# A change to a kernel

A Trainium2 kernel in raw Bass. Each change is traced through the code before it is run; then its result is given, and at the end why.

## The inputs

From the reference program:

~~~python
kernel_name = 'mk_adaln_d1_jaxref_r8_610ca8'
~~~

The reference program's inputs, by name, type and shape:

~~~text
L0_attn_hidden_states: float32 [1, 1024, 512]
L0_attn_scales_q: float32 [4, 4096]
L0_attn_scales_k: float32 [4, 1024]
L0_attn_scales_v: float32 [4, 1024]
L0_attn_scales_o: float32 [32, 512]
L0_attn_qw_q: int32 [512, 4096]
L0_attn_qw_k: int32 [512, 1024]
L0_attn_qw_v: int32 [512, 1024]
L0_attn_qw_o: int32 [4096, 512]
L0_ffn_W_gate: float16 [1792, 512]
L0_ffn_W_up: float16 [1792, 512]
L0_ffn_W_down: float16 [512, 1792]
L0_c: float32 [1, 512]
L0_wmod: float32 [512, 3072]
~~~

## The kernel

This version passes the check below. Parts that the changes do not touch are left out, as marked.

~~~python
from contextlib import ExitStack
from concourse import mybir
ALU = mybir.AluOpType
ACT = mybir.ActivationFunctionType
AX = mybir.AxisListType
F32 = mybir.dt.float32
F32R = mybir.dt.float32r
BF16 = mybir.dt.bfloat16
F16 = mybir.dt.float16
I32 = mybir.dt.int32
P = 128
S, H = 1024, 512
NH, NKV, HD = 32, 8, 128
HPG = NH // NKV
M = 1792
KT = H // P
ST = S // P
QB = 512
NB = S // QB
TPB = QB // P
# ... lines 21 to 23 left out
JWK, JWV, JWQ, JWO = 0, 1, 2, 2 + HPG
SCALE = float(HD) ** -0.5
EPS = 1e-5
# ... lines 27 to 29 left out
def f32(ap):
    return ap.bitcast(F32)
class Allocator:
    def __init__(self, nc, ctx):
        self.nc, self.ctx = nc, ctx
    def sbuf(self, name, shape, dt=F32):
        return self.ctx.enter_context(self.nc.sbuf_tensor(name, shape, dt))
# ... lines 37 to 40 left out
    def psum(self, name, shape, dt=F32):
        return self.ctx.enter_context(self.nc.psum_tensor(name, shape, dt))
    def sem(self, name):
        return self.ctx.enter_context(self.nc.semaphore(name))
class Normalise:
    def __init__(self, al, tag, x, xn, z, shift, scale1, ident, hT_hi, hT_lo):
        self.x, self.xn, self.z, self.shift, self.scale1 = x, xn, z, shift, scale1
        self.ident, self.hT_hi, self.hT_lo = ident, hT_hi, hT_lo
# ... lines 49 to 52 left out
    def use(self, banks, columns=None):
        self.banks = banks
        if columns is not None:
            self.stats, self.mv, self.var, self.std, self.rstd, self.fix = columns
    def tokens_dve(self, dve, b):
        x, mv, var, std, rstd, fix = self.x, self.mv, self.var, self.std, self.rstd, self.fix
        tiles, half = range(b * TPB, (b + 1) * TPB), slice(b * TPB, (b + 1) * TPB)
        for i in tiles:
            dve.bn_stats(self.stats[:, i, :], x[:, i, :]).then_inc(self.stats_done, 1)
        for i in tiles:
            dve.wait_ge(self.stats_done, i + 1)
            dve.bn_aggr(mv[:, i, :], self.stats[:, i, :]).then_inc(self.aggr_done, 1)
        dve.wait_ge(self.aggr_done, (b + 1) * TPB)
        dve.tensor_scalar(var[:, half], mv[:, half, 1], EPS, None, ALU.add).then_inc(self.var_done, 1)
        step = 5 * b
        dve.wait_ge(self.std_done, b + 1)
        dve.reciprocal(rstd[:, half], std[:, half]).then_inc(self.rstd_done, 1)
        dve.wait_ge(self.rstd_done, step + 1)
        dve.tensor_tensor(fix[:, half], rstd[:, half], rstd[:, half], ALU.mult).then_inc(self.rstd_done, 1)
        dve.wait_ge(self.rstd_done, step + 2)
        dve.tensor_tensor(fix[:, half], fix[:, half], var[:, half], ALU.mult).then_inc(self.rstd_done, 1)
        dve.wait_ge(self.rstd_done, step + 3)
        dve.tensor_scalar(fix[:, half], fix[:, half], -0.5, 1.5, ALU.mult, ALU.add).then_inc(self.rstd_done, 1)
        dve.wait_ge(self.rstd_done, step + 4)
        dve.tensor_tensor(rstd[:, half], rstd[:, half], fix[:, half], ALU.mult).then_inc(self.rstd_done, 1)
        dve.wait_ge(self.rstd_done, step + 5)
        for i in tiles:
            dve.tensor_scalar(self.xn[:, i, :], x[:, i, :], mv[:, i, 0:1], rstd[:, i:i + 1],
                              ALU.subtract, ALU.mult).then_inc(self.xn_done, 1)
    def root_act(self, act, b):
        half = slice(b * TPB, (b + 1) * TPB)
        act.wait_ge(self.var_done, b + 1)
        act.activation(self.std[:, half], self.var[:, half], ACT.Sqrt).then_inc(self.std_done, 1)
    def piece_pe(self, pe, n):
        b, kt = n // KT, n % KT
        if kt == 0:
            pe.wait_ge(self.xn_done, (b + 1) * TPB)
        banks = len(self.banks)
        if n >= banks:
            pe.wait_ge(self.modulated, n - banks + 1)
        for t in range(TPB):
            mm = pe.transpose(self.banks[n % banks][:, t * P:(t + 1) * P],
                              self.xn[:, b * TPB + t, kt * P:(kt + 1) * P], self.ident[:, :])
        mm.then_inc(self.turned, 1)
    def piece_act(self, act, n):
        b, kt = n // KT, n % KT
        act.wait_ge(self.turned, n + 1)
        if n >= 2:
            act.wait_ge(self.lo_done, n - 1)
        act.activation(self.z[:, n % 2, :], self.banks[n % len(self.banks)], ACT.Identity,
                       bias=self.shift[:, kt:kt + 1], scale=self.scale1[:, kt:kt + 1]).then_inc(self.modulated, 1)
        act.wait_ge(self.modulated, n + 1)
        act.copy(self.hT_hi[:, kt, b * QB:(b + 1) * QB], self.z[:, n % 2, :]).then_inc(self.hi_done, 1)
    def piece_lo(self, eng, n):
        b, kt = n // KT, n % KT
        c = slice(b * QB, (b + 1) * QB)
        eng.wait_ge(self.hi_done, n + 1)
        eng.tensor_tensor(self.hT_lo[:, kt, c], self.z[:, n % 2, :], f32(self.hT_hi[:, kt, c]),
                          ALU.subtract).then_inc(self.lo_done, 1)
def chunks_of(n):
    b, t = n // (HPG * TPB), n % TPB
    first = n if b == 0 else HPG * TPB + 2 * (n - HPG * TPB)
# ... lines 115 to 125 left out
def attention_phase(nc, hT_hi, hT_lo, acc, ident, masks, kT_hi, kT_lo, pT_hi, pT_lo, x, z2, norm2, gates, mod_cols, raw,
# ... lines 127 to 130 left out
    with ctx:
        al = Allocator(nc, ctx)
        sbuf, psum, sem = al.sbuf, al.psum, al.sem
        cosT, sinT = sbuf("cosT", [P, S]), sbuf("sinT", [P, S])
        v_hi, v_lo = sbuf("v_hi", [P, ST, HD], F32R), sbuf("v_lo", [P, ST, HD], F32R)
        kv_parts = [al.sbuf_shared(n, [P, KT, HD], [P, H]) for n in ("wk_hi", "wk_lo", "wv_hi", "wv_lo")]
        q_parts = [[al.sbuf_shared(f"wq_{n}{h}", [P, KT, HD], [P, H]) for n in ("hi", "lo")] for h in range(HPG)]
        (wk_hi, wk_lo, wv_hi, wv_lo), kv_places = [x[0] for x in kv_parts], [x[1] for x in kv_parts]
        wq_hi, wq_lo = [x[0][0] for x in q_parts], [x[1][0] for x in q_parts]
# ... lines 140 to 144 left out
        qT_hi, qT_lo = sbuf("qT_hi", [P, 2, QB], F32R), sbuf("qT_lo", [P, 2, QB], F32R)
        swapped, roped = sbuf("swapped", [P, QB]), sbuf("roped", [P, QB])
        cosed, sined = gates[:, 0, :], gates[:, 1, :]
        probs = sbuf("probs", [P, 2, S])
        vT = probs[:, 0, :]
        roped_k = sbuf("roped_k", [P, NB, QB])
        (ctx_hi, w_shift), (ctx_lo, w_scale1) = (al.sbuf_shared(n, [P, HPG, QB]) for n in ("ctx_hi", "ctx_lo"))
        ctx_full = sbuf("ctx_full", [P, QB])
        r_spread = z2
        neg_max = sbuf("neg_max", [P, 2])
        mod_sign, mod_mag = sbuf("mod_sign", [P, 2 * KT]), sbuf("mod_mag", [P, 2 * KT])
        row_sum = sbuf("row_sum", [P, 2, TPB])
        row_recip = sbuf("row_recip", [P, 2, TPB])
        ps = psum("ps", [P, 8, 512])
# ... lines 159 to 182 stand in the diff
        gate_ready, gate_copied = sem("gate_ready"), sem("gate_copied")
        residual_scaled = [sem("residual_scaled_pool"), sem("residual_scaled_dve")]
        residual_added = [sem(f"residual_added{b}") for b in range(NB)]
        tables_loaded = sem("tables_loaded")
        w_loaded = [sem("w_loaded0"), sem("w_loaded1")]
        w_dequant, w_hi_done, w_lo_done = sem("w_dequant"), sem("w_hi_done"), sem("w_lo_done")
        k_proj, k_swapped, k_cos, k_sin, k_roped, k_hi_done, k_lo_done = (
            sem(n) for n in ("k_proj", "k_swapped", "k_cos", "k_sin", "k_roped", "k_hi_done", "k_lo_done"))
        v_proj, v_copied, v_turned, v_hi_done, v_lo_done = (
            sem(n) for n in ("v_proj", "v_copied", "v_turned", "v_hi_done", "v_lo_done"))
        q_proj, q_swapped, q_cos, q_sin, q_roped, q_hi_done, q_lo_done = (
            sem(n) for n in ("q_proj", "q_swapped", "q_cos", "q_sin", "q_roped", "q_hi_done", "q_lo_done"))
        scores_ready, min_ready, probs_ready = sem("scores_ready"), sem("min_ready"), sem("probs_ready")
        turn_ready, turn_hi, turn_lo = sem("turn_ready"), sem("turn_hi"), sem("turn_lo")
        recip_ready, r_turned, r_copied = sem("recip_ready"), sem("r_turned"), sem("r_copied")
        ctx_ready, ctx_scaled, ctx_hi_done, ctx_lo_done = (
            sem(n) for n in ("ctx_ready", "ctx_scaled", "ctx_hi_done", "ctx_lo_done"))
        out_ready, out_added = sem("out_ready"), sem("out_added")
# ... lines 201 to 209 left out
        def jobs_in(g, u, last):
            before = sum(len(x) for x in JOBS_IN[:u])
            jobs = []
            for i, k in enumerate(JOBS_IN[u]):
# ... lines 214 to 220 left out
        def out_tile(g, u, t, first):
            if u == 0:
                return None if first else (1, t, g * ST - TPB + t, CTX)
            if (u - OUT_AT, t) in OUT_SLOTS:
                i = OUT_SLOTS.index((u - OUT_AT, t))
                return 0, i, g * ST + i, PROJ
# ... lines 227 to 237 left out
        def w_parts(k):
            if k == JWK:
                hi, lo = wk_hi, wk_lo
            elif k == JWV:
                hi, lo = wv_hi, wv_lo
            elif k < JWO:
                hi, lo = wq_hi[k - JWQ], wq_lo[k - JWQ]
            else:
                return wo_hi[k - JWO][:, :], wo_lo[k - JWO][:, :]
            return hi[:, :, :].rearrange("p t n -> p (t n)"), lo[:, :, :].rearrange("p t n -> p (t n)")
# ... lines 248 to 253 left out
        def wait_bank(eng, g, kind, number):
            at = USES.index((kind, number))
            if at < 2 and g == 0:
                return
            before, k = USES[at - 2]
            gb = g if at >= 2 else g - 1
            if before == "T":
                eng.wait_ge(turn_lo, gb * CHUNKS + k + 1)
            else:
                eng.wait_ge(r_copied, gb * UNITS + k + 1)
        def chunk(bank, nj):
            return TURN[bank][:, 0:nj * P].rearrange("p (j q) -> p j q", q=P)
# ... lines 266 to 271 stand in the diff
            eng.wait_ge(scaled, count)
            eng.tensor_tensor(acc[:, i, :], acc[:, i, :], x[:, i, :], ALU.add).then_inc(done, 1)
        @block.sync
        def _(sp):
            def load_job(g, k, slot):
                sp.dma_start(w_int[:, slot, :], wjobs[g, k]).then_inc(w_loaded[slot], 16)
                sp.dma_start(w_scale[:, slot, :], sjobs[g, k].partition_broadcast(P)).then_inc(w_loaded[slot], 16)
            def load_x(b, loaded):
                sp.dma_start(x[:, b * TPB:(b + 1) * TPB, :],
                             x_dram[b * QB:(b + 1) * QB, :].rearrange("(t p) n -> p t n", p=P)).then_inc(loaded[b], 16)
            def load_mod2(j):
                col, places, _ = MOD2[j]
                for kt in range(KT):
                    sp.dma_start(places[kt][:, :], wmod_dram[kt * P:(kt + 1) * P, col * H:(col + 1) * H])\
# ... lines 286 to 294 stand in the diff
            load_x(1, x_loaded)
            for k in range(1, AHEAD):
                if k >= 2:
                    sp.wait_ge(w_dequant, k - 1)
                load_job(0, k, k % 2)
                if k == 1:
                    sp.dma_start(cosT[:, :], cos_dram).then_inc(tables_loaded, 16)
                    sp.dma_start(sinT[:, :], sin_dram).then_inc(tables_loaded, 16)
            for g, k, number, slot in all_jobs(0, False)[:2]:
                sp.wait_ge(w_dequant, number - 1)
                load_job(g, k, slot)
            def body(g, first, last):
# ... lines 307 to 309 left out
                for u in range(UNITS):
# ... lines 311 to 314 left out
                    if last and u in MOD2_LOAD:
                        j = MOD2_LOAD.index(u)
                        if j == 0:
                            sp.wait_ge(v_proj, NKV * NB)
                        elif j == 1:
                            sp.wait_ge(mod2_sums, KT)
                        else:
                            sp.wait_ge(q_proj, g * UNITS + HPG + 2 * (j - 1))
                        load_mod2(j)
                if last:
                    sp.wait_ge(ctx_ready, NKV * UNITS)
                    for b in range(NB):
# ... lines 327 to 332 left out
        def _(pool):
            pool.memset(ones[:, :], 1.0).then_inc(ones_ready, 1)
            def w_lo(number, k, slot):
                hi, lo = w_parts(k)
                pool.wait_ge(w_hi_done, number + 1)
                pool.tensor_tensor(lo, w_full[:, slot, :], f32(hi), ALU.subtract).then_inc(w_lo_done, 1)
            def q_add(unit):
                pool.wait_ge(q_sin, unit + 1)
                pool.tensor_tensor(roped[:, :], cosed, sined, ALU.add).then_inc(q_roped, 1)
            def ctx_lo_part(g, u):
# ... lines 343 to 354 stand in the diff
            pool.memset(f32(pT_lo[:, 7, 2 * P:3 * P]), 0.0).then_inc(ctx_lo_done, 1)
            for k in (4, 5):
                w_lo(k, k, k % 2)
            q_add(0)
            pool.memset(acc[:, :, :], 0.0).then_inc(out_added, 1)
            def body(g, first, last):
                for u in range(UNITS):
                    if not (last and u == UNITS - 1):
                        pool.wait_ge(q_lo_done, g * UNITS + u + 1)
                        q_add(g * UNITS + u + 1)
                    for w in range(UNITS):
                        if ctx_split_slot(w)[0] == u:
                            ctx_lo_part(g, w)
                    for _, k, number, slot in jobs_in(g, u, last):
                        w_lo(number, k, slot)
                ctx_lo_part(g, UNITS - 2)
                if last:
# ... lines 372 to 381 left out
                    pool.wait_ge(norm2.lo_done, 2)
                    for n in range(2, KT):
                        norm2.piece_lo(pool, n)
            over_groups(body)
        @block.scalar
        def _(act):
            def w_hi(number, k, slot):
                act.wait_ge(w_dequant, number + 1)
                act.copy(w_parts(k)[0], w_full[:, slot, :]).then_inc(w_hi_done, 1)
            def swap_halves(src):
                act.copy(swapped[0:64, :], src[64:128, :])
                return act.copy(swapped[64:128, :], src[0:64, :])
            def q_swap(unit, src):
                act.wait_ge(q_proj, unit + 1)
                swap_halves(src).then_inc(q_swapped, 1)
            def q_hi(unit, u):
                act.wait_ge(q_roped, unit + 1)
                act.copy(qT_hi[:, u % 2, :], roped[:, :]).then_inc(q_hi_done, 1)
            def turn(g, n):
                for c, j0, nj in chunks_of(n):
                    act.wait_ge(turn_ready, g * CHUNKS + c + 1)
                    act.copy(turned_parts(n, j0, nj)[0], chunk(bank_of("T", c), nj)).then_inc(turn_hi, 1)
            def r_copy(g, u):
# ... lines 405 to 407 left out
                act.copy(r_spread[:, u % 2, :], TURN[bank_of("R", u)]).then_inc(r_copied, 1)
            def ctx_hi_part(g, u):
# ... lines 410 to 412 left out
                act.copy(ctx_hi[:, u % HPG, :], ctx_full[:, :]).then_inc(ctx_hi_done, 1)
            def k_swap(g, half):
                act.wait_ge(k_proj, g * NB + half + 1)
                if half:
                    act.wait_ge(k_sin, g * NB + half)
                swap_halves(KEYS[half]).then_inc(k_swapped, 1)
            def k_hi(g, half):
                act.wait_ge(k_roped, g * NB + half + 1)
                act.copy(kT_hi[:, half * QB:(half + 1) * QB], roped_k[:, half, :]).then_inc(k_hi_done, 1)
            def v_copy(g, half):
                act.wait_ge(v_proj, g * NB + half + 1)
                act.copy(vT[:, half * QB:(half + 1) * QB], VALUES[half]).then_inc(v_copied, 1)
            def v_hi_part(g):
                act.wait_ge(v_turned, g + 1)
# ... lines 427 to 457 stand in the diff
                    width = (u // HPG * TPB + t + 1) * P
                    more = not (last and u == UNITS - 1)
                    if t == 0 and more:
                        q_swap(g * UNITS + u + 1, PROJ)
                    if n >= 2:
                        turn(g, n - 2)
                    if u and t == 2:
                        r_copy(g, u - 1)
                    act.wait_ge(min_ready, g * TILES + n + 1)
                    act.activation(probs[:, n % 2, 0:width], SCORES[n % 2][:, 0:width], ACT.Exp,
                                   bias=neg_max[:, n % 2:n % 2 + 1], scale=-1.0,
                                   accum_out=row_sum[:, u % 2, t:t + 1]).then_inc(probs_ready, 1)
                    if t == 1 and more:
                        q_hi(g * UNITS + u + 1, u + 1)
# ... lines 472 to 475 left out
                    if 2 <= t < 2 + len(jobs):
                        _, k, number, slot = jobs[t - 2]
                        w_hi(number, k, slot)
                ctx_hi_part(g, UNITS - 2)
                if not last:
                    k_swap(g + 1, 0)
                    k_swap(g + 1, 1)
                turn(g, TILES - 2)
                if not last:
                    k_hi(g + 1, 0)
                    v_copy(g + 1, 0)
                turn(g, TILES - 1)
                r_copy(g, UNITS - 1)
                if not last:
                    k_hi(g + 1, 1)
                    v_copy(g + 1, 1)
# ... lines 492 to 494 left out
                else:
                    for j in range(2):
                        act.wait_ge(gate_ready, j + 1)
                        act.copy(gates[:, j, :], GATE_ROWS[j]).then_inc(gate_copied, 1)
                    norm2.root_act(act, 0)
# ... lines 500 to 504 left out
        def _(dve):
            def dequant(g, k, number, slot, count):
                dve.wait_ge(w_loaded[slot], count * 32)
                if not (isinstance(number, int) and number < 2):
                    dve.wait_ge(w_lo_done, number - 1)
                dve.scalar_tensor_tensor(out=w_full[:, slot, :], in0=w_int[:, slot, :], scalar=-ZERO,
                                         in1=w_scale[:, slot, :], op0=ALU.add, op1=ALU.mult).then_inc(w_dequant, 1)
            def q_rope(unit, u, src, first=False):
                c = slice(u // HPG * QB, (u // HPG + 1) * QB)
                dve.wait_ge(q_swapped, unit + 1)
                if not first:
                    dve.wait_ge(q_roped, unit)
                dve.scalar_tensor_tensor(out=cosed, in0=src, scalar=-SCALE, in1=cosT[:, c],
                                         op0=ALU.mult, op1=ALU.mult).then_inc(q_cos, 1)
                dve.scalar_tensor_tensor(out=sined, in0=swapped[:, :], scalar=-SCALE, in1=sinT[:, c],
                                         op0=ALU.mult, op1=ALU.mult).then_inc(q_sin, 1)
            def q_lo_part(unit, u):
                dve.wait_ge(q_hi_done, unit + 1)
                dve.tensor_tensor(qT_lo[:, u % 2, :], roped[:, :], f32(qT_hi[:, u % 2, :]),
                                  ALU.subtract).then_inc(q_lo_done, 1)
            def k_rope(g, half):
# ... lines 526 to 528 left out
                dve.tensor_tensor(roped_k[:, half, :], KEYS[half], cosT[:, c], ALU.mult).then_inc(k_cos, 1)
                if not isinstance(g, int) or g:
                    dve.wait_ge(q_roped, g * UNITS + 1)
                dve.tensor_tensor(sined, swapped[:, :], sinT[:, c], ALU.mult).then_inc(k_sin, 1)
                dve.wait_ge(k_cos, i)
                dve.wait_ge(k_sin, i)
                dve.tensor_tensor(roped_k[:, half, :], roped_k[:, half, :], sined, ALU.add).then_inc(k_roped, 1)
                dve.wait_ge(k_roped, i)
            def k_lo_part(g, half):
                c = slice(half * QB, (half + 1) * QB)
                dve.wait_ge(k_hi_done, g * NB + half + 1)
                dve.tensor_tensor(kT_lo[:, c], roped_k[:, half, :], f32(kT_hi[:, c]),
                                  ALU.subtract).then_inc(k_lo_done, 1)
            def v_lo_part(g):
                dve.wait_ge(v_hi_done, g + 1)
                dve.tensor_tensor(v_lo[:, :, :].rearrange("p t d -> p (t d)"), VTURN,
                                  f32(v_hi[:, :, :].rearrange("p t d -> p (t d)")), ALU.subtract).then_inc(v_lo_done, 1)
            def turn(g, n):
                for c, j0, nj in chunks_of(n):
                    hi, lo = turned_parts(n, j0, nj)
                    dve.wait_ge(turn_hi, g * CHUNKS + c + 1)
                    dve.tensor_tensor(lo, chunk(bank_of("T", c), nj), f32(hi), ALU.subtract).then_inc(turn_lo, 1)
            def recip(g, u):
# ... lines 552 to 554 left out
                dve.reciprocal(row_recip[:, u % 2, :], row_sum[:, u % 2, :]).then_inc(recip_ready, 1)
            def ctx_scale(g, u):
# ... lines 557 to 559 left out
                dve.tensor_tensor(ctx_full[:, :], CTX, r_spread[:, u % 2, :], ALU.mult).then_inc(ctx_scaled, 1)
            def out_add(number, tile, src):
                dve.wait_ge(out_ready, number + 1)
                dve.tensor_tensor(acc[:, tile, :], src, acc[:, tile, :], ALU.add).then_inc(out_added, 1)
            def weigh(rows, kt, total, sums, count):
                if kt == 0:
                    dve.tensor_scalar(total, rows, c_silu[:, kt:kt + 1], None, ALU.mult).then_inc(sums, 1)
                else:
                    dve.wait_ge(sums, count)
                    dve.scalar_tensor_tensor(out=total, in0=rows, scalar=c_silu[:, kt:kt + 1], in1=total,
                                             op0=ALU.mult, op1=ALU.add).then_inc(sums, 1)
            def mod2_sum(j, kt):
                _, places, total = MOD2[j]
                dve.wait_ge(mod2_loaded[j], 16 * KT)
                weigh(places[kt][:, :], kt, total, mod2_sums, j * KT + kt)
            def mod2_columns():
                gates, rest = slice(0, 2 * KT), slice(2 * KT, 3 * KT)
                dve.wait_ge(mod2_ready, 1)
                dve.tensor_scalar(mod_sign[:, :], PROJ[:, gates], 0.0, 2.0, ALU.is_ge, ALU.mult).then_inc(mod2_steps, 1)
                dve.tensor_scalar(mod_mag[:, :], PROJ[:, gates], -1.0, None, ALU.mult).then_inc(mod2_steps, 1)
                dve.tensor_copy(mod_cols[:, rest], PROJ[:, rest]).then_inc(mod2_steps, 1)
                dve.tensor_scalar(mod_cols[:, 3 * KT:4 * KT], PROJ[:, 3 * KT:4 * KT], 1.0, None,
                                  ALU.add).then_inc(mod2_steps, 1)
                dve.wait_ge(mod2_steps, 4)
                dve.tensor_tensor(mod_mag[:, :], mod_mag[:, :], PROJ[:, gates], ALU.max).then_inc(mod2_steps, 1)
                dve.wait_ge(mod2_steps, 5)
                dve.tensor_scalar(mod_mag[:, :], mod_mag[:, :], 0.25, None, ALU.max).then_inc(mod2_steps, 1)
# ... lines 587 to 623 stand in the diff
                    u, t = n // TPB, n % TPB
                    width = (u // HPG * TPB + t + 1) * P
                    more = not (last and u == UNITS - 1)
                    if t == 0 and u:
                        recip(g, u - 1)
                    dve.wait_ge(scores_ready, g * TILES + n + 1)
                    dve.tensor_reduce(neg_max[:, n % 2:n % 2 + 1], SCORES[n % 2][:, 0:width], AX.X,
                                      ALU.min).then_inc(min_ready, 1)
                    if pending is not None:
                        b, i, number, bank = pending
                        if first and number == 0:
                            dve.wait_ge(out_added, 1)
                        out_add(number, b * TPB + i, bank)
                    pending = out_tile(g, u, t, first)
                    if t == 0 and more:
                        q_rope(g * UNITS + u + 1, (u + 1) % UNITS, PROJ)
                    if t == 2 and more:
                        q_lo_part(g * UNITS + u + 1, u + 1)
                    jobs = jobs_in(g, u, last)
                    if 1 <= t < 1 + len(jobs):
                        gj, k, number, slot = jobs[t - 1]
                        before = sum(len(x) for x in JOBS_IN[:u]) + t - 1
                        dequant(gj, k, number, slot, AHEAD // 2 + g * (JOBS // 2) + before // 2 + 1)
# ... lines 647 to 666 left out
                dve.tensor_tensor(ctx_lo[:, HPG - 1, :], ctx_full[:, :], f32(ctx_hi[:, HPG - 1, :]),
                                  ALU.subtract).then_inc(ctx_lo_done, 1)
# ... lines 669 to 691 left out
        def _(pe):
            def projected(out, w_hi, w_lo, b, tiles=range(KT)):
                c = slice(b * QB, (b + 1) * QB)
                for kt in tiles:
                    pe.matmul(out, w_hi[:, kt, :], hT_hi[:, kt, c], start=(kt == 0), stop=False)
                    pe.matmul(out, w_hi[:, kt, :], hT_lo[:, kt, c], start=False, stop=False)
                    mm = pe.matmul(out, w_lo[:, kt, :], hT_hi[:, kt, c], start=False, stop=(kt == KT - 1))
                return mm
            def scores(g, n):
# ... lines 701 to 705 left out
                if n == 0:
                    pe.wait_ge(k_lo_done, (g + 1) * NB)
# ... lines 708 to 717 left out
            def turn(g, n):
                pe.wait_ge(probs_ready, g * TILES + n + 1)
                for c, j0, nj in chunks_of(n):
# ... lines 721 to 724 left out
                    for j in range(nj):
                        mm = pe.transpose(TURN[bank_of("T", c)][:, j * P:(j + 1) * P],
                                          probs[:, n % 2, (j0 + j) * P:(j0 + j + 1) * P], ident[:, :])
                    mm.then_inc(turn_ready, 1)
            def turn_recips(g, u):
                pe.wait_ge(recip_ready, g * UNITS + u + 1)
                wait_bank(pe, g, "R", u)
                for t in range(TPB):
                    mm = pe.transpose(TURN[bank_of("R", u)][:, t * P:(t + 1) * P],
                                      row_recip[:, u % 2, t:t + 1].to_broadcast([P, P]), ident[:, :])
                mm.then_inc(r_turned, 1)
            def times_v(g, u, side):
# ... lines 737 to 743 left out
                c = slice(side * 2 * P, (side + 1) * 2 * P)
                tiles = b * TPB + 2 * side + 2
                for j in range(tiles):
                    at = j + TPB * (1 - b)
                    pe.matmul(CTX[:, c], v_hi[:, j, :], pT_hi[:, at, c], start=(j == 0), stop=False)
                    pe.matmul(CTX[:, c], v_hi[:, j, :], pT_lo[:, at, c], start=False, stop=False)
                    mm = pe.matmul(CTX[:, c], v_lo[:, j, :], pT_hi[:, at, c], start=False, stop=(j == tiles - 1))
                if side == 1:
                    mm.then_inc(ctx_ready, 1)
            def project_out(tt, out):
                q = slice(tt * P, (tt + 1) * P)
                for h in range(HPG):
                    pe.matmul(out, ctx_hi[:, h, q], wo_hi[h][:, :], start=(h == 0), stop=False)
                    pe.matmul(out, ctx_hi[:, h, q], wo_lo[h][:, :], start=False, stop=False)
                    mm = pe.matmul(out, ctx_lo[:, h, q], wo_hi[h][:, :], start=False, stop=(h == HPG - 1))
                mm.then_inc(out_ready, 1)
            def keys(g):
                for half in range(NB):
                    projected(KEYS[half], wk_hi, wk_lo, half).then_inc(k_proj, 1)
            def values(g, half):
                if half == 0 and not (isinstance(g, int) and g == 0):
                    pe.wait_ge(probs_ready, g * TILES)
                projected(VALUES[half], wv_hi, wv_lo, half).then_inc(v_proj, 1)
            def turn_values(g):
                pe.wait_ge(v_copied, (g + 1) * NB)
                for j in range(ST):
                    mm = pe.transpose(VTURN[:, j * P:(j + 1) * P], vT[:, j * P:(j + 1) * P], ident[:, :])
                mm.then_inc(v_turned, 1)
            def mod_columns(out, sums, ready):
                for j, rows in enumerate(sums):
                    for kt in range(KT):
# ... lines 775 to 798 stand in the diff
            pe.wait_ge(w_lo_done, AHEAD)
            pe.wait_ge(ctx_lo_done, 1)
            scores(0, 0)
            def output(g, u, t, first):
                tile = out_tile(g, u, t, first)
                if tile is not None:
                    b, i, number, bank = tile
                    if i == 0:
                        pe.wait_ge(ctx_lo_done, 1 + (g * UNITS + HPG if b == 0 else g * UNITS))
# ... lines 808 to 812 left out
            def queries(g, u, t, last):
                quarters = q_quarters(u, t, last)
                if quarters:
                    w = (u + 2) % UNITS
                    if quarters[0] == 0:
# ... lines 818 to 821 left out
                        if u + 2 >= UNITS:
                            k = JWQ + w % HPG
                            number = [x[2] for x in all_jobs(g, last) if x[1] == k][0]
                            pe.wait_ge(w_lo_done, number + 1)
                    mm = projected(PROJ, wq_hi[w % HPG], wq_lo[w % HPG], w // HPG, quarters)
                    if quarters[-1] == KT - 1:
                        mm.then_inc(q_proj, 1)
            def body(g, first, last):
# ... lines 830 to 863 left out
                else:
# ... lines 865 to 867 left out
                    for j in range(2):
                        for kt in range(KT):
                            col = mod_cols[:, j * KT + kt:j * KT + kt + 1]
                            mm = pe.matmul(GATE_ROWS[j][:, kt * P:(kt + 1) * P], col.to_broadcast([P, P]), ident[:, :],
                                           start=True, stop=True)
                        mm.then_inc(gate_ready, 1)
# ... lines 874 to 880 left out
def ffn_phase(nc, hT_hi, hT_lo, x, norm2, gate, raw, loaded, ffn_dram, out_dram):
    ctx = ExitStack()
    with ctx:
        al = Allocator(nc, ctx)
        sbuf, psum, sem = al.sbuf, al.psum, (lambda n: al.sem("ffn_" + n))
# ... lines 886 to 891 left out
        ps = psum("ffn_ps", [P, 8, 512])
        gu_cast, down_cast, gate_up, silued, product, hi_done, lo_done, down = (
# ... lines 894 to 898 left out
        def over_steps(eng, body, first=0, after=None):
# ... lines 900 to 974 left out
        def _(pe):
            for n in range(KT, NB * KT):
                norm2.piece_pe(pe, n)
            def project(b, i, s):
# ... lines 979 to 985 left out
                for a in range(2):
                    for kt in range(KT):
                        pe.matmul(ps[:, 2 * s + a, :], w_gu[s][:, a * KT + kt, :], hT_hi[:, kt, c],
                                  start=(kt == 0), stop=False)
                        mm = pe.matmul(ps[:, 2 * s + a, :], w_gu[s][:, a * KT + kt, :], hT_lo[:, kt, c],
                                       start=False, stop=(kt == KT - 1))
                mm.then_inc(gate_up, 1)
            def project_down(m, s, first=False, last=False):
                pe.wait_ge(lo_done, m + 1)
                for t in range(TPB):
                    q = slice(t * P, (t + 1) * P)
                    pe.matmul(ps[:, 4 + t, :], mid_hi[s][:, q], w_down[s][:, :], start=first, stop=False)
                    mm = pe.matmul(ps[:, 4 + t, :], mid_lo[s][:, q], w_down[s][:, :], start=False, stop=last)
                mm.then_inc(down, 1)
            def body(b, i, s):
# ... lines 1001 to 1004 left out
                first = isinstance(i, int) and i == 0
# ... lines 1006 to 1013 left out
def build(nc, x, wmod, c, wjobs, sjobs, ffn, cos, sin, ident_dram, masks_dram, r_scratch, out):
    ctx = ExitStack()
    with ctx:
        al = Allocator(nc, ctx)
        hT_hi, hT_lo = al.sbuf("hT_hi", [P, KT, S], F32R), al.sbuf("hT_lo", [P, KT, S], F32R)
        acc = al.sbuf("acc", [P, ST, H])
        ident = al.sbuf("ident", [P, P])
        masks = al.sbuf("masks", [P, 2, P], BF16)
        mod_cols = al.sbuf("mod_cols", [P, 4 * KT])
        gates, z2 = al.sbuf("gates", [P, 2, H]), al.sbuf("z2", [P, 2, QB])
# ... lines 1024 to 1078 left out
~~~

## The check

Each version is built for the chip and then run in the instruction-level simulator with its race detector on. The run must end, and the outputs must be finite and agree with the reference within bounds. A version can fail by a data race, a semaphore race, a deadlock, NaN or inf, wrong values, a read of memory that it has not written, or a refusal by the build. The simulator fills memory that was never written with NaN and refuses most reads of bytes that still belong to an earlier tile.

## Change 1, to the kernel above

~~~diff
--- before.py
+++ after.py
@@ -159,24 +159,29 @@
         SCORES = [ps[:, 0:2, :].rearrange("p a n -> p (a n)"), ps[:, 2:4, :].rearrange("p a n -> p (a n)")]
         TURN, CTX, PROJ = [ps[:, 4, :], ps[:, 5, :]], ps[:, 6, :], ps[:, 7, :]
         xn = acc
-        z = probs[:, 0, :].rearrange("p (a n) -> p a n", n=QB)
         mod1_rows = probs[:, 1, :].rearrange("p (a n) -> p a n", n=H)
         c_col, c_silu, ones = sbuf("c_col", [P, KT]), sbuf("c_silu", [P, KT]), sbuf("ones", [P, 1])
         mod1 = sbuf("mod1", [P, 2 * KT])
         columns = [sbuf("ln_" + n, [P, ST, k] if k else [P, ST])
                    for n, k in (("stats", 6), ("mv", 2), ("var", 0), ("std", 0), ("rstd", 0), ("fix", 0))]
-        norm = Normalise(al, "n1_", x, xn, z, mod1[:, 0:KT], mod1[:, KT:2 * KT], ident, hT_hi, hT_lo)
-        norm.use(TURN, columns)
+        ln_stats, ln_mv, ln_var, ln_std, ln_rstd, ln_fix = columns
+        PIECES = [TURN[0], TURN[1], ps[:, 1, :], ps[:, 3, :]]
+        PIECE_Z = [probs[:, 0, 0:QB], probs[:, 0, QB:S], z2[:, 0, :], z2[:, 1, :]]
         norm2.use(TURN, columns)
         MOD2 = [(2, kv_places, roped_k[:, 0, :]),
                 (5, kv_places, roped_k[:, 1, :]),
                 (3, q_places[0], w_scale[:, 0, :]),
                 (4, q_places[1], w_scale[:, 1, :])]
         MOD2_LOAD, MOD2_SUM = (0, 3, 4, 5), (2, 4, 6, 7)
-        c_loaded, consts_loaded, wmod_loaded = sem("c_loaded"), sem("consts_loaded"), sem("wmod_loaded")
+        c_loaded, consts_loaded = sem("c_loaded"), sem("consts_loaded")
+        shift_loaded, scale_loaded = sem("shift_loaded"), sem("scale_loaded")
+        n1_stats, n1_aggr, n1_var, n1_std, n1_rstd, n1_xn, n1_turned = (
+            sem("n1_" + n) for n in ("stats", "aggr", "var", "std", "rstd", "xn", "turned"))
+        n1_z, n1_hi, n1_lo_even, n1_lo_odd = (sem("n1_" + n) for n in ("z", "hi", "lo_even", "lo_odd"))
+        scale_sums, shift_scaled = sem("scale_sums"), sem("shift_scaled")
         x_loaded = [sem(f"x_loaded{b}") for b in range(NB)]
         silu_done, ones_ready = sem("silu_done"), sem("ones_ready")
-        mod1_sums, mod1_ready, mod1_copied = sem("mod1_sums"), sem("mod1_ready"), sem("mod1_copied")
+        shift_sums, mod1_ready, mod1_copied = sem("shift_sums"), sem("mod1_ready"), sem("mod1_copied")
         mod2_loaded = [sem(f"mod2_loaded{j}") for j in range(len(MOD2))]
         mod2_sums, mod2_ready, mod2_steps = sem("mod2_sums"), sem("mod2_ready"), sem("mod2_steps")
         x_again = [sem(f"x_again{b}") for b in range(NB)]
@@ -266,6 +271,12 @@
         KEYS, VALUES = [ps[:, 0, :], ps[:, 1, :]], [ps[:, 2, :], ps[:, 3, :]]
         GATE_ROWS = [PROJ, TURN[1]]
         VTURN = ps[:, 4:6, :].rearrange("p a n -> p (a n)")
+        def piece_at(n):
+            return n % KT, slice(n // KT * QB, (n // KT + 1) * QB)
+        def piece_lo(eng, n, done):
+            kt, c = piece_at(n)
+            eng.wait_ge(n1_hi, n + 1)
+            eng.tensor_tensor(hT_lo[:, kt, c], PIECE_Z[n % KT], f32(hT_hi[:, kt, c]), ALU.subtract).then_inc(done, 1)
         def gate_tile(eng, i, scaled):
             eng.tensor_tensor(acc[:, i, :], acc[:, i, :], gates[:, 0, :], ALU.mult).then_inc(scaled, 1)
         def add_x(eng, i, scaled, count, done):
@@ -286,9 +297,9 @@
                         .then_inc(mod2_loaded[j], 16)
             sp.dma_start(c_col[:, :], c_dram).then_inc(c_loaded, 16)
             load_x(0, x_loaded)
-            for j, w in enumerate((w_shift, w_scale1)):
+            for j, (w, loaded) in enumerate(((w_shift, shift_loaded), (w_scale1, scale_loaded))):
                 sp.dma_start(w[:, :, :], wmod_dram[:, j * H:(j + 1) * H].rearrange("(t p) n -> p t n", p=P))\
-                    .then_inc(wmod_loaded, 16)
+                    .then_inc(loaded, 16)
             sp.dma_start(ident[:, :], ident_dram).then_inc(consts_loaded, 16)
             sp.dma_start(masks[:, :, :], masks_dram).then_inc(consts_loaded, 16)
             load_job(0, 0, 0)
@@ -343,12 +354,23 @@
                 pool.wait_ge(ctx_hi_done, g * UNITS + u + 1)
                 pool.tensor_tensor(ctx_lo[:, u % HPG, :], ctx_full[:, :], f32(ctx_hi[:, u % HPG, :]),
                                    ALU.subtract).then_inc(ctx_lo_done, 1)
+            for kt in range(1, KT):
+                if kt == 1:
+                    so_far = w_shift[:, 0, :]
+                else:
+                    so_far = mod1_rows[:, 0, :]
+                    pool.wait_ge(shift_sums, kt - 1)
+                pool.wait_ge(shift_scaled, kt + 1)
+                pool.tensor_tensor(mod1_rows[:, 0, :], so_far, w_shift[:, kt, :], ALU.add).then_inc(shift_sums, 1)
             w_lo(0, 0, 0)
-            for n in range(KT):
-                norm.piece_lo(pool, n)
-            for k in (1, 2, 3):
-                w_lo(k, k, k % 2)
-            pool.wait_ge(norm.lo_done, NB * KT)
+            piece_lo(pool, 0, n1_lo_even)
+            piece_lo(pool, 2, n1_lo_even)
+            w_lo(1, 1, 1)
+            w_lo(2, 2, 0)
+            piece_lo(pool, 4, n1_lo_even)
+            piece_lo(pool, 6, n1_lo_even)
+            w_lo(3, 3, 1)
+            pool.wait_ge(n1_lo_odd, KT)
             pool.memset(f32(pT_hi[:, 5, 0:P]), 0.0)
             pool.memset(f32(pT_lo[:, 5, 0:P]), 0.0)
             pool.memset(f32(pT_hi[:, 7, 2 * P:3 * P]), 0.0)
@@ -427,31 +449,42 @@
                 act.copy(v_hi[:, :, :].rearrange("p t d -> p (t d)"), VTURN).then_inc(v_hi_done, 1)
             act.wait_ge(c_loaded, 16)
             act.activation(c_silu[:, :], c_col[:, :], ACT.Silu).then_inc(silu_done, 1)
-            norm.root_act(act, 0)
+            def piece_hi(n):
+                kt, c = piece_at(n)
+                act.wait_ge(n1_z, n + 1)
+                act.copy(hT_hi[:, kt, c], PIECE_Z[n % KT]).then_inc(n1_hi, 1)
+            def root(b):
+                half = slice(b * TPB, (b + 1) * TPB)
+                act.wait_ge(n1_var, b + 1)
+                act.activation(ln_std[:, half], ln_var[:, half], ACT.Sqrt).then_inc(n1_std, 1)
+            root(0)
+            act.wait_ge(silu_done, 1)
+            act.wait_ge(shift_loaded, 16)
+            for kt in range(KT):
+                act.activation(w_shift[:, kt, :], w_shift[:, kt, :], ACT.Copy,
+                               scale=c_silu[:, kt:kt + 1]).then_inc(shift_scaled, 1)
             w_hi(0, 0, 0)
-            act.wait_ge(mod1_copied, 2)
+            root(1)
             for n in range(KT):
-                if n == 2:
-                    norm.root_act(act, 1)
-                norm.piece_act(act, n)
+                piece_hi(n)
             w_hi(1, 1, 1)
-            norm.piece_act(act, KT)
-            norm.piece_act(act, KT + 1)
             w_hi(2, 2, 0)
-            norm.piece_act(act, KT + 2)
-            norm.piece_act(act, KT + 3)
+            for n in range(KT, NB * KT):
+                piece_hi(n)
+            k_swap(0, 0)
             w_hi(3, 3, 1)
-            k_swap(0, 0)
             k_hi(0, 0)
+            act.wait_ge(n1_lo_even, KT)
+            act.wait_ge(n1_lo_odd, KT)
+            v_copy(0, 0)
+            q_swap(0, CTX)
+            w_hi(4, 4, 0)
+            q_hi(0, 0)
             k_swap(0, 1)
-            w_hi(4, 4, 0)
+            w_hi(5, 5, 1)
             k_hi(0, 1)
-            w_hi(5, 5, 1)
-            v_copy(0, 0)
             v_copy(0, 1)
-            q_swap(0, CTX)
             v_hi_part(0)
-            q_hi(0, 0)
             def body(g, first, last):
                 for n in range(TILES):
                     u, t = n // TPB, n % TPB
@@ -587,37 +620,81 @@
                 dve.wait_ge(mod2_steps, 6)
                 dve.scalar_tensor_tensor(out=mod_cols[:, gates], in0=mod_sign[:, :], scalar=-1.0, in1=mod_mag[:, :],
                                          op0=ALU.add, op1=ALU.mult).then_inc(mod2_steps, 1)
-            dve.wait_ge(x_loaded[0], 16)
-            norm.tokens_dve(dve, 0)
+            def token_sums(b):
+                dve.wait_ge(x_loaded[b], 16)
+                for i in range(b * TPB, (b + 1) * TPB):
+                    dve.bn_stats(ln_stats[:, i, :], x[:, i, :]).then_inc(n1_stats, 1)
+                for i in range(b * TPB, (b + 1) * TPB):
+                    dve.wait_ge(n1_stats, i + 1)
+                    dve.bn_aggr(ln_mv[:, i, :], ln_stats[:, i, :]).then_inc(n1_aggr, 1)
+                half = slice(b * TPB, (b + 1) * TPB)
+                dve.wait_ge(n1_aggr, (b + 1) * TPB)
+                dve.tensor_scalar(ln_var[:, half], ln_mv[:, half, 1], EPS, None, ALU.add).then_inc(n1_var, 1)
+            def tokens(b):
+                half, step = slice(b * TPB, (b + 1) * TPB), 5 * b
+                rstd, fix, var = ln_rstd[:, half], ln_fix[:, half], ln_var[:, half]
+                dve.wait_ge(n1_std, b + 1)
+                dve.reciprocal(rstd, ln_std[:, half]).then_inc(n1_rstd, 1)
+                dve.wait_ge(n1_rstd, step + 1)
+                dve.tensor_tensor(fix, rstd, rstd, ALU.mult).then_inc(n1_rstd, 1)
+                dve.wait_ge(n1_rstd, step + 2)
+                dve.tensor_tensor(fix, fix, var, ALU.mult).then_inc(n1_rstd, 1)
+                dve.wait_ge(n1_rstd, step + 3)
+                dve.tensor_scalar(fix, fix, -0.5, 1.5, ALU.mult, ALU.add).then_inc(n1_rstd, 1)
+                dve.wait_ge(n1_rstd, step + 4)
+                dve.tensor_tensor(rstd, rstd, fix, ALU.mult).then_inc(n1_rstd, 1)
+                dve.wait_ge(n1_rstd, step + 5)
+                for i in range(b * TPB, (b + 1) * TPB):
+                    dve.tensor_scalar(xn[:, i, :], x[:, i, :], ln_mv[:, i, 0:1], ln_rstd[:, i:i + 1],
+                                      ALU.subtract, ALU.mult).then_inc(n1_xn, 1)
+            def piece_z(n):
+                kt = n % KT
+                dve.wait_ge(n1_turned, n + 1)
+                if n >= KT:
+                    if n % 2:
+                        dve.wait_ge(n1_lo_odd, (n - KT) // 2 + 1)
+                    else:
+                        dve.wait_ge(n1_lo_even, (n - KT) // 2 + 1)
+                dve.tensor_scalar(PIECE_Z[n % KT], PIECES[n % KT], mod1[:, KT + kt:KT + kt + 1], mod1[:, kt:kt + 1],
+                                  ALU.mult, ALU.add).then_inc(n1_z, 1)
+            token_sums(0)
+            tokens(0)
+            dve.wait_ge(silu_done, 1)
+            dve.wait_ge(scale_loaded, 16)
+            for kt in range(KT):
+                weigh(w_scale1[:, kt, :], kt, mod1_rows[:, 1, :], scale_sums, kt)
             dequant(0, 0, 0, 0, 1)
-            dve.wait_ge(silu_done, 1)
-            dve.wait_ge(wmod_loaded, 32)
-            for kt in range(KT):
-                for j, w in enumerate((w_shift, w_scale1)):
-                    weigh(w[:, kt, :], kt, mod1_rows[:, j, :], mod1_sums, 2 * kt + j - 1)
-            dve.wait_ge(mod1_ready, 1)
+            token_sums(1)
+            dve.wait_ge(mod1_ready, 2)
             dve.tensor_copy(mod1[:, 0:KT], CTX[:, 0:KT]).then_inc(mod1_copied, 1)
             dve.tensor_scalar(mod1[:, KT:2 * KT], CTX[:, KT:2 * KT], 1.0, None, ALU.add).then_inc(mod1_copied, 1)
-            dve.wait_ge(x_loaded[1], 16)
-            norm.tokens_dve(dve, 1)
+            dve.wait_ge(mod1_copied, 2)
+            piece_z(0)
+            piece_z(1)
+            piece_z(2)
+            piece_lo(dve, 1, n1_lo_odd)
+            piece_z(3)
+            piece_lo(dve, 3, n1_lo_odd)
             dequant(0, 1, 1, 1, 1)
-            dve.wait_ge(norm.lo_done, KT)
-            norm.piece_lo(dve, KT)
+            tokens(1)
             dequant(0, 2, 2, 0, 2)
-            norm.piece_lo(dve, KT + 1)
-            norm.piece_lo(dve, KT + 2)
+            dve.wait_ge(tables_loaded, 32)
+            for n in (KT, KT + 1):
+                piece_z(n)
+            piece_lo(dve, KT + 1, n1_lo_odd)
+            for n in (KT + 2, KT + 3):
+                piece_z(n)
+            piece_lo(dve, KT + 3, n1_lo_odd)
             dequant(0, 3, 3, 1, 2)
-            norm.piece_lo(dve, KT + 3)
-            dve.wait_ge(tables_loaded, 32)
             k_rope(0, 0)
             k_lo_part(0, 0)
             dequant(0, 4, 4, 0, 3)
+            q_rope(0, 0, CTX, first=True)
+            q_lo_part(0, 0)
+            dequant(0, 5, 5, 1, 3)
             k_rope(0, 1)
             k_lo_part(0, 1)
-            dequant(0, 5, 5, 1, 3)
-            q_rope(0, 0, CTX, first=True)
             v_lo_part(0)
-            q_lo_part(0, 0)
             def body(g, first, last):
                 pending = None
                 for n in range(TILES):
@@ -775,24 +852,44 @@
                         mm = pe.matmul(out[:, j * KT + kt:j * KT + kt + 1], rows[:, kt * P:(kt + 1) * P], ones[:, :],
                                        start=True, stop=True)
                 mm.then_inc(ready, 1)
+            def pieces(b):
+                pe.wait_ge(n1_xn, (b + 1) * TPB)
+                for n in range(b * KT, (b + 1) * KT):
+                    kt = n % KT
+                    if b:
+                        pe.wait_ge(n1_z, n - KT + 1)
+                    for t in range(TPB):
+                        mm = pe.transpose(PIECES[kt][:, t * P:(t + 1) * P], xn[:, b * TPB + t, kt * P:(kt + 1) * P],
+                                          ident[:, :])
+                    mm.then_inc(n1_turned, 1)
+            def wait_piece(n):
+                if n % 2:
+                    pe.wait_ge(n1_lo_odd, n // 2 + 1)
+                else:
+                    pe.wait_ge(n1_lo_even, n // 2 + 1)
+            pe.wait_ge(consts_loaded, 32)
+            pieces(0)
             pe.wait_ge(ones_ready, 1)
-            pe.wait_ge(mod1_sums, 2 * KT)
-            mod_columns(CTX, [mod1_rows[:, j, :] for j in range(2)], mod1_ready)
-            pe.wait_ge(consts_loaded, 32)
-            for n in range(KT + 2):
-                norm.piece_pe(pe, n)
+            pe.wait_ge(shift_sums, KT - 1)
+            mod_columns(CTX[:, 0:KT], [mod1_rows[:, 0, :]], mod1_ready)
+            pe.wait_ge(scale_sums, KT)
+            mod_columns(CTX[:, KT:2 * KT], [mod1_rows[:, 1, :]], mod1_ready)
             pe.wait_ge(w_lo_done, 1)
-            pe.wait_ge(norm.lo_done, KT)
-            projected(KEYS[0], wk_hi, wk_lo, 0).then_inc(k_proj, 1)
-            for n in range(KT + 2, NB * KT):
-                norm.piece_pe(pe, n)
-            pe.wait_ge(norm.lo_done, NB * KT)
-            projected(KEYS[1], wk_hi, wk_lo, 1).then_inc(k_proj, 1)
+            for kt in range(KT):
+                wait_piece(kt)
+                mm = projected(KEYS[0], wk_hi, wk_lo, 0, [kt])
+            mm.then_inc(k_proj, 1)
+            pieces(1)
             pe.wait_ge(w_lo_done, 2)
             values(0, 0)
+            pe.wait_ge(w_lo_done, 3)
+            pe.wait_ge(mod1_copied, 2)
+            projected(CTX, wq_hi[0], wq_lo[0], 0).then_inc(q_proj, 1)
+            for kt in range(KT):
+                wait_piece(KT + kt)
+                mm = projected(KEYS[1], wk_hi, wk_lo, 1, [kt])
+            mm.then_inc(k_proj, 1)
             values(0, 1)
-            pe.wait_ge(w_lo_done, 3)
-            projected(CTX, wq_hi[0], wq_lo[0], 0).then_inc(q_proj, 1)
             pe.wait_ge(w_lo_done, 4)
             projected(PROJ, wq_hi[1], wq_lo[1], 0).then_inc(q_proj, 1)
             turn_values(0)
~~~

### Trace

1. Hunks in order.
- Names: `norm` goes. PIECES is banks 4, 5, 1, 3; PIECE_Z is two halves of probs slot 0 plus the two rows of z2. New n1_* semaphores appear, with separate shift/scale loads.
- Helpers `piece_at` and `piece_lo` are added.
- Sync: the two wmod loads signal separate semaphores.
- Pool: three shift adds, then pieces 0, 2, w_lo 1, 2, pieces 4, 6, w_lo 3, a wait on n1_lo_odd, then memsets.
- Scalar: scales w_shift in place, piece_hi, and a new order of k_swap, q_swap, w_hi, q_hi and v_copy.
- Vector: token_sums/tokens, scale sums, piece_z, odd piece_lo, and a new order of q_rope, q_lo_part, dequant 5 and k_rope 1.
- PE: `pieces`, `wait_piece`, KEYS projections cut per kt, and CTX projection moved before KEYS[1].

2. Modulation vectors. ACT multiplies w_shift rows after `act.wait_ge(silu_done, 1)` and `shift_loaded, 16`. Pool at kt=1 waits shift_scaled 2 and adds rows 0 and 1. At kt=2 it waits shift_sums 1 and shift_scaled 3; at kt=3 it waits 2 and 4. The final shift_sums is 3, which is PE's `KT - 1`. DVE scale_sums reaches 4 after waits of 1, 2, 3. PE fills CTX columns 0:4 and 4:8 and mod1_ready becomes 2. DVE waits 2, so it does not read CTX while PE writes it. `mod1_copied, 2` then precedes piece_z(0). Operands are fp32 in SBUF for Pool, with PSUM read by DVE only, which suits each engine.

3. First-half pieces. PE waits n1_xn 4 and writes banks 4, 5, 1, 3. DVE z0, z1, z2 follow n1_turned 1, 2, 3. ACT hi0 waits n1_z 1; Pool lo0 and lo2 wait n1_hi 1 and 3; DVE lo1 waits n1_hi 2. KEYS[0] is bank 0, and its kt steps wait even 1, odd 1, even 2, odd 2. Each count has a single incrementing engine, so no increment can stand in for another.

4. Second-half pieces. For n=4..7 PE waits n1_z 1..4 before reusing the bank. DVE z4 waits even 1, z5 odd 1, z6 even 2, z7 odd 2, so each PIECE_Z slot's lo read has finished. The hi read has also finished, since lo waits for hi. These agree for first, middle and last trips.

5. Does KEYS[1] enter bank 1 too early? PIECES[2] and KEYS[1] are both `ps[:, 1, :]`. PE's first KEYS[1] matmul follows wait_piece(4), which is `n1_lo_even` >= 3. That proves hi4 and z4. DVE issues z4, z5, lo5 and only then z6, which reads bank 1. `w_lo_done, 3` proves only dequant 2, which precedes z4 on DVE. `mod1_copied` is older still. Nothing printed orders the z6 read before the start=True write at kt=0; the wait for piece 6 comes only at kt=2. This is a missing order. PE has values(0,0) and the CTX projection to run first, so the stale order may not occur in time, yet the accesses remain unordered.

6. Other banks. values(0,0) uses bank 2, which holds no piece. values(0,1) uses bank 3 after wait_piece(7), which implies z7. CTX is rewritten after mod1_copied 2. These are closed by their waits.

7. probs slot 0 as vT: v_copy(0,0) follows `n1_lo_even, KT` and `n1_lo_odd, KT`, so every z reader has finished. Pool's memset of acc (xn) follows n1_lo_odd 4, which implies z7 and turned 8.

8. The early dequant chain. dequant 2 waits w_lo_done 1, which needs w_hi 1 and dequant 0; all come earlier on their queues. dequant 3 waits w_lo_done 2: Pool w_lo(1) waits w_hi 2, and ACT issues w_hi(1) after hi3. dequant 4 waits w_lo_done 3: Pool w_lo(2) needs w_hi(2), before hi4. These progress. Pool lo4, lo6 and w_lo(3) also progress, since ACT reaches w_hi(3) after k_swap(0,0), whose k_proj 1 is already available.

9. The shared `swapped` buffer. k_swap(0,0) is read by k_sin 1; ACT's k_hi(0,0) waits k_roped 1, so q_swap(0) may overwrite it. k_swap(0,1) would follow q_hi(0,0), which waits q_roped 1 and so covers the q_sin read. The data order is sound if q_roped is reached.

10. Is q_roped 1 reached? Its increment is in `q_add(0)` on Pool. Pool's unchanged lines are `for k in (4, 5): w_lo(k, k, k % 2)` and then `q_add(0)`. w_lo(4) waits w_hi_done 5; ACT issues `w_hi(4, 4, 0)` after q_swap(0), and DVE's dequant 4 precedes q_rope, so this one passes. w_lo(5) waits w_hi_done 6. On ACT the new order is `w_hi(4, 4, 0)`, `q_hi(0, 0)`, `k_swap(0, 1)`, `w_hi(5, 5, 1)`. q_hi(0,0) waits q_roped 1. So ACT waits for Pool's q_add(0), while Pool waits at w_lo(5) for an ACT copy behind that wait.

11. A second arm of the same cycle: DVE issues `q_lo_part(0, 0)` before `dequant(0, 5, 5, 1, 3)`. q_lo_part waits q_hi_done 1, held at ACT. Hence w_dequant 6 also never arrives. The old order had w_hi(5) and dequant 5 ahead of q_hi and q_lo_part, which let Pool through. No other printed line increments q_roped, and neither w_hi_done nor w_dequant has another source before the group body. The Trainium skill's page on debugging hangs names an unsatisfiable set of semaphore waits as a usual cause.

12. PE would stop as well: KEYS[1] and values can finish, but `turn_values(0)` waits v_copied 2, and ACT's `v_copy(0, 1)` is behind q_hi(0,0); w_lo_done 6 (`AHEAD`, if that is six, its line being left out), awaited after it, is not reached either. No engine can break the loop.

13. Weighing. The cycle Pool w_lo(5) → ACT w_hi(5) → ACT q_hi(0,0) → Pool q_add(0) is closed on every schedule. The bank 1 gap of step 5 comes earlier in the program, but real timing probably puts z6 first, so it bites only if the detector judges by order alone. The certain fault ranks first: the forecast is a hang during the prologue, with a data race as the main alternative.

Verdict before the run: it deadlocks (chance of passing: 2 in 100).

### Result

The version failed with a data race.

~~~text
PsumBankConflict: PSUM bank conflict (core 0): PE WRITE(ps) and the earlier DVE READ(ps) both use PSUM bank 1, partitions 0-31, and nothing orders them: the earlier instruction is DVE instruction #55 and engine PE is only synchronized with DVE instructions through #52.
Prior Instruction I-3217 : DVE TensorScalarPtr wait:S[n1_lo_even]>=2 out=[dt.float32@z2_set:[[1024, 128], [1, 512]]] in=[dt.float32@ps_set+512:[[4096, 128], [1, 512]], dt.float32@mod1_set+6:[[8, 128], [1, 1]], dt.float32@mod1_set+2:[[8, 128], [1, 1]]] op0=AluOpType.mult reverse0=False op1=AluOpType.add reverse1=False apply_transpose=False is_tensor_scalar_addr=False is_scalar_tensor_tensor=False is_tensor_tensor_scan=False negate_second_output=False  update:S[n1_z]++1
Current Instruction I-6115 :  PE Matmult wait:S[n1_lo_even]>=3 out=[dt.float32@ps_set+512:[[4096, 128], [1, 512]]] in=[dt.float32r@hT_hi_set+512:[[4096, 128], [1, 512]], dt.float32r@wk_hi_set:[[512, 128], [1, 128]]] start_tensor_calc=True stop_tensor_calc=False tile_size=(128, 128) tile_position=(0, 0) 
~~~

## Trying a fix

Step 5 found it: DVE #55, the bank 1 read under n1_lo_even >= 2, is z6; PE's KEYS[1] write holds n1_lo_even >= 3, reaching DVE only through #52. PE needs n1_z 7 first. Steps 10 and 11's separate cycle needs q_add(0) before w_lo(5).

~~~diff
--- before.py
+++ after.py
@@ -376,7 +376,7 @@
             pool.memset(f32(pT_hi[:, 7, 2 * P:3 * P]), 0.0)
             pool.memset(f32(pT_lo[:, 7, 2 * P:3 * P]), 0.0).then_inc(ctx_lo_done, 1)
-            for k in (4, 5):
-                w_lo(k, k, k % 2)
+            w_lo(4, 4, 0)
             q_add(0)
+            w_lo(5, 5, 1)
             pool.memset(acc[:, :, :], 0.0).then_inc(out_added, 1)
             def body(g, first, last):
@@ -886,4 +886,5 @@
             pe.wait_ge(mod1_copied, 2)
             projected(CTX, wq_hi[0], wq_lo[0], 0).then_inc(q_proj, 1)
+            pe.wait_ge(n1_z, KT + 3)
             for kt in range(KT):
                 wait_piece(KT + kt)
~~~

n1_z 7 is z6's own increment, and z6 needs nothing from KEYS[1], so the new wait orders bank 1 without a cycle. With q_add(0) ahead of w_lo(5), q_roped 1 releases q_hi, then q_lo_part, dequant 5 and w_hi(5). Pool still counts w_lo_done in job order. Bank 3 is covered by wait_piece(7). The remaining risk is a reordered dependency in left-out lines; a pass is likely. Chance of passing: 85 in 100.

The patched version passed the check.

The run confirms that the two edits together leave no fault the check finds; the patched version was not run on a chip. The new wait cures the race. It orders no more than bank 1 needs, since the first `KEYS[1]` matmul, at kt=0, already overwrites the piece that `piece_z(6)` reads. No run tested the Pool hunk alone. That cycle "needs" no Pool edit in particular: moving `w_hi(5, 5, 1)` and `dequant(0, 5, 5, 1, 3)` earlier would also open it.

## Why change 1 failed

Two engines that use the same 32-partition quadrant of one PSUM bank need an order, even when the earlier access is a read: the message applies this to bank 1, partitions 0-31. The Trainium skill's PSUM page says that the chip does not arbitrate such accesses, that a collision raises an error, and that a colliding read mostly gets wrong data. A chip is therefore exposed: an overlap collides, and an early PE write destroys piece 6 before it is read. How often real timing does this is not run.

The earlier kernel kept its pieces in the two TURN banks and put `pe.wait_ge(norm.lo_done, NB * KT)` before `KEYS[1]`.

The trace in hindsight. Step 5 found the exact pair; step 13 ranked it wrongly. It said the gap "bites only if the detector judges by order alone" and let probable timing count against it. The message shows the checker does judge by order: the DVE read was earlier, yet the write was refused. The printed code also showed which fault is met first. PE needs `w_lo_done` 3 and `n1_lo_even` 3 to reach the bad matmul, and neither depends on the cycle, which starts at Pool's `w_lo(5)`.

The cycle of steps 10 and 11 stands on the printed lines, but the failing run stopped before showing it, so the hang is not run.

To carry over. When one wait for all pieces is cut into a wait per piece, check for every PSUM bank the consumer rewrites that the waits ahead of its first write there cover every earlier reader of that bank on another engine. Rank an unordered pair by whether both instructions are reached before a later hang, not by likely timing.
